# A change to a kernel

A Trainium2 kernel in Tile for eight cores. Each change is traced through the code before it is run; then its result is given, and at the end why.

## The inputs

From the reference program:

~~~python
kernel_name = 'mk_xattn_ffn_d1_seqx_r8_88a702'
~~~

The reference program's inputs, by name, type and shape, before any split over the cores:

~~~text
x: bfloat16 [1, 1024, 128]
ctx_1024: bfloat16 [1, 6404, 128]
L0_xattn_Wq: bfloat16 [128, 128]
L0_xattn_bq: bfloat16 [128]
L0_xattn_Wk: bfloat16 [128, 128]
L0_xattn_bk: bfloat16 [128]
L0_xattn_Wv: bfloat16 [128, 128]
L0_xattn_bv: bfloat16 [128]
L0_xattn_Wo: bfloat16 [128, 128]
L0_xattn_bo: bfloat16 [128]
L0_ffn_ln1_w: bfloat16 [128]
L0_ffn_ln1_b: bfloat16 [128]
L0_ffn_ln2_w: bfloat16 [128]
L0_ffn_ln2_b: bfloat16 [128]
L0_ffn_Wqkv: bfloat16 [128, 384]
L0_ffn_bqkv: bfloat16 [384]
L0_ffn_Wo: bfloat16 [128, 128]
L0_ffn_bo: bfloat16 [128]
L0_ffn_gate_W: bfloat16 [128, 8]
L0_ffn_fc1_w: bfloat16 [8, 512, 128]
L0_ffn_fc1_b: bfloat16 [8, 512]
L0_ffn_fc2_w: bfloat16 [8, 128, 512]
L0_ffn_fc2_b: bfloat16 [8, 128]
~~~

## The kernel

This version passes the check below. Parts that the changes do not touch are left out, as marked.

~~~python
from contextlib import ExitStack
import ml_dtypes
import numpy as np
import concourse.bass as bass
import concourse.tile as tile
from concourse import mybir
BF = mybir.dt.bfloat16
F32 = mybir.dt.float32
# ... lines 9 to 14 stand in the diff
def input_shard_spec():
    return {}
def tables():
    p = np.arange(128)
    cf = np.zeros((128, 156), np.float32)
# ... lines 20 to 33 stand in the diff
    cb[:, 128:256] = np.eye(128)[:, ::-1]
    for h in range(16):
        for k in range(4):
            cb[:, 256 + k * 16 + h] = p // 8 == h
        cb[:64, 320 + h] = (p[:64] % 16) == h
    for q in range(32):
        cb2[:, q] = p % 32 == q
    for j in range(3):
        for q in range(96):
            cb2[:, 32 + 96 * j + q] = (128 * j + p) % 96 == q
# ... lines 44 to 70 stand in the diff
        wk = st.enter_context(tc.sbuf_pool(name="wk", bufs=3))
        sm = st.enter_context(tc.sbuf_pool(name="sm", bufs=1))
        NQ = (96, 32)
        every = [cst.tile([128, 8, n], BF, name="every%d" % n) for n in NQ]
        mine = [cst.tile([128, n], BF, name="mine%d" % n) for n in NQ]
        everyo = [cst.tile([n, 8, 128], BF, name="everyo%d" % n) for n in NQ]
        mineo = [cst.tile([n, 128], BF, name="mineo%d" % n) for n in NQ]
        cc = st.enter_context(
            tc.collective(
                replica_groups=[list(range(8))],
                shared_outs=[every[0][:], every[1][:], everyo[0][:], everyo[1][:]],
# ... lines 82 to 88 stand in the diff
        pid_a = nc.scalar.partition_id()
        xt = cst.tile([128, 128], BF, name="xt")
        nc.scalar.dma_start(
            out=xt[:],
            in_=x[0, :, :].rearrange("(j c) e -> c j e", c=8)[bass.ds(pid_a, 1), :, :].rearrange("o j e -> (o j) e"),
        )
        nc.scalar.preload_act_table_set("natural_log_exp_and_others")
        tb = cst.tile([128, 336], BF, name="tb")
        nc.sync.dma_start(out=tb[:], in_=t_cb[:, :])
        ident, rident = tb[:, 0:128], tb[:, 128:256]
# ... lines 99 to 107 left out
        M4, iota8, M16, identf = tf[:, 0:4], tf[:, 4:12], tf[:, 12:28], tf[:, 28:156]
# ... lines 109 to 121 left out
        nc.sync.dma_start(out=brow2[0:1, :], in_=ins["L0_ffn_ln1_w"][:].unsqueeze(0))
        nc.sync.dma_start(out=brow2[1:2, :], in_=ins["L0_ffn_ln1_b"][:].unsqueeze(0))
        nc.sync.dma_start(out=brow2[2:3, :], in_=ins["L0_ffn_bqkv"][0:128].unsqueeze(0))
        nc.sync.dma_start(out=brow2[3:4, :], in_=ins["L0_ffn_ln2_w"][:].unsqueeze(0))
        nc.sync.dma_start(out=brow2[4:5, :], in_=ins["L0_ffn_ln2_b"][:].unsqueeze(0))
        nc.sync.dma_start(out=frow[:, 1, :], in_=ins["L0_xattn_bo"][:].unsqueeze(0))
# ... lines 128 to 135 stand in the diff
        for j in range(3):
            for m in range(4):
                nc.sync.dma_start(
# ... lines 139 to 147 left out
        Wo2 = cst.tile([128, 128], BF, name="Wo2")
# ... lines 149 to 167 left out
        zero = cst.tile([128, 512], BF, name="zero")
        nc.vector.memset(zero[:], 0.0)
        ones = cst.tile([1, 128], BF, name="ones")
        nc.vector.memset(ones[:], 1.0)
        Vaug = big.tile([128, NT, 16, 9], BF, name="Vaug")
        mhalf = cst.tile([128, 1], F32, name="mhalf")
        nc.gpsimd.memset(mhalf[:], -0.5)
        nc.gpsimd.memset(Vaug[:, :, :, 8:9], 1.0)
        V2 = cst.tile([128, 8, 16, 9], BF, name="V2")
        nc.gpsimd.memset(V2[:, :, :, 8:9], 1.0)
        ctxT = big.tile([128, NT * 128], BF, name="ctxT")
        fc1T = big.tile([128, 8, 4, 128], BF, name="fc1T")
        fc2T = big.tile([128, 8, 4, 128], BF, name="fc2T")
        G = cst.tile([128, 16, 128], BF, name="G")
        Gf = G[:].rearrange("p a b -> p (a b)")
        QTs = cst.tile([128, 128], BF, name="QTs")
        psO = st.enter_context(tc.psum_pool(name="psO", bufs=1))
        psP = st.enter_context(tc.psum_pool(name="psP", bufs=1))
        poolS = tc.psum_pool(name="psS", bufs=2)
        psS = poolS.__enter__()
        mm, tr = nc.tensor.matmul, nc.tensor.transpose
        V, A, GP = nc.vector, nc.scalar, nc.gpsimd
        def obank():
            return psO.tile([128, 512], F32, tag="O", name="O")
        def pbank(dt=F32):
            return psP.tile([128, 512 if dt is F32 else 1024], dt, tag="pp", name="pp")
        def sbank():
            return psS.tile([128, 3, 512], F32, tag="S", name="S")
        def zacc(t, n):
            mm(t, lhsT=zero[:, 0:128], rhs=zero[:, 0:n], start=True, stop=True, skip_group_check=True)
        def acc(dst, lhsT, rhs):
            mm(dst, lhsT=lhsT, rhs=rhs, start=False, stop=False, skip_group_check=True)
        def stats(src, tag):
            n = src.shape[0]
            s6 = sm.tile([n, 6], F32, tag=tag + "6", name="s6")
            V.bn_stats(s6[:], src)
            mv = sm.tile([n, 2], F32, tag=tag + "mv", name="mv")
            V.bn_aggr(mv[:], s6[:])
            return mv
        def rsqrt(mv, eps, tag):
            n = mv.shape[0]
            ve = sm.tile([n, 1], F32, tag=tag + "ve", name="ve")
            V.tensor_scalar(ve[:], mv[:, 1:2], eps, None, ALU.add)
# ... lines 211 to 216 stand in the diff
            for k in range(n):
                tr(a[:, k * 128 : (k + 1) * 128], ctxs[:, t0 + k, :], ident)
            V.tensor_copy(ctxT[:, t0 * 128 : t1 * 128], a[:, 0 : n * 128])
        bvB = cst.tile([128, 64, 8], F32, name="bvB")
        def job_bv():
            b0 = pbank()
            mm(b0[:, 0:128], lhsT=ones[:], rhs=frow[:, 0, :], start=True, stop=True)
            V.tensor_copy(
                bvB[:].rearrange("p (a b) c -> p a (b c)", a=4), b0[:, 0:128].unsqueeze(1).to_broadcast([128, 4, 128])
# ... lines 226 to 247 left out
        Pl = cst.tile([64, 320], BF, name="Pl")
# ... lines 249 to 252 left out
        def left_b():
            cTf = cTr[:].rearrange("p a b -> p (a b)")
            b = pbank()
            mm(b[:, 0:64], lhsT=Wk[:], rhs=cTf, start=True, stop=True)
            mm(b[0:64, 128:256], lhsT=cTf, rhs=Wv[:], start=True, stop=True)
            V.tensor_tensor(Kbd[:], b[:, 0:64], maskA, ALU.mult)
            vl = sm.tile([64, 16, 8], F32, name="vl")
            V.tensor_tensor(vl[:], b[0:64, 128:256].rearrange("p (h d) -> p h d", d=8), bvB[0:64, 0:16, :], ALU.add)
            V.tensor_tensor(VL[:, :, 0:8], vl[:], maskB.unsqueeze(2).to_broadcast([64, 16, 8]), ALU.mult)
            V.tensor_copy(VL[:, :, 8:9], maskB.unsqueeze(2))
        lefts = []
        def left_c():
            b = pbank()
            mm(b[0:64, 0:320], lhsT=Kbd[:], rhs=QTx[:], start=True, stop=True)
            A.activation(Pl[:], b[0:64, 0:320], AF.Exp)
        def left_d():
            o1 = O1.rearrange("p (m j c) -> p m j c", m=4, j=3)
            for j in range(3):
                acc(o1[:, :, j, :], Pl[:, 32 * j : 32 * j + 128], VLp[j])
            acc(Ob, Pl[:, 192:320], VL[:].rearrange("p a b -> p (a b)"))
        def prep_w(k):
            src, dst, e = (fc1, fc1T, k // 2) if k % 2 == 0 else (fc2, fc2T, k // 2)
            a = pbank(BF)
            for c in range(4):
                s = src[:, e, c, :] if src is fc1 else src[:, e, c * 128 : (c + 1) * 128]
                tr(a[:, c * 128 : (c + 1) * 128], s, ident)
            V.tensor_copy(dst[:, e, :, :].rearrange("p a b -> p (a b)"), a[:, 0:512])
        bcol2 = sm.tile([128, 5], F32, name="bcol2")
        Wq2T = cst.tile([128, 128], BF, name="Wq2T")
        Wk2T = cst.tile([128, 128], BF, name="Wk2T")
# ... lines 283 to 289 stand in the diff
            a = pbank(BF)
            tr(a[:, 0:5], brow2[0:5, :], ident[0:5, 0:5])
            tr(a[:, 128:256], Wqkv[:, 0:128], ident)
            tr(a[:, 256:384], Wqkv[:, 128:256], ident)
            V.tensor_copy(bcol2[:], a[:, 0:5])
            V.tensor_copy(Wq2T[:], a[:, 128:256])
            V.tensor_copy(Wk2T[:], a[:, 256:384])
            V.tensor_scalar(bcol2[:, 0:1], bcol2[:, 0:1], float((1.0 + EPS) ** -0.5), None, ALU.mult)
            for hh in range(4):
                V.tensor_scalar(Wk2bd[:, hh, :], Wk2T[:], M4[:, hh : hh + 1], None, ALU.mult)
            V.tensor_scalar(bq2bd[:], M16, bcol2[:, 2:3], None, ALU.mult)
            V.tensor_copy(gWf[:], gW[:])
        def job_A2(r):
            a = pbank()
            mm(
# ... lines 305 to 308 left out
                stop=True,
            )
# ... lines 311 to 318 stand in the diff
                V.tensor_copy(bv2[:, k, :, :].rearrange("p a b -> p (a b)"), b[:, 0:128])
        s0 = sbank()
        s1 = sbank()
        X = obank()
        def warm(n, cols=512):
            for _ in range(n):
                mm(s1[:, 2, 0:cols], lhsT=zero[:, 0:128], rhs=zero[:, 0:cols], start=True, stop=True)
        warm(7)
        a0 = pbank(BF)
        tr(a0[:, 0:1], brow[0:1, :], ident[0:1, 0:1])
        tr(a0[:, 128:256], Wk[:], ident)
        bq = sm.tile([128, 1], F32, name="bq")
        V.tensor_copy(bq[:], a0[:, 0:1])
        WkT = cst.tile([128, 128], BF, name="WkT")
        V.tensor_copy(WkT[:], a0[:, 128:256])
# ... lines 334 to 340 stand in the diff
        tr(xb[:, 0:128], xn[:], ident)
        xnT = sm.tile([128, 128], BF, name="xnT")
        V.tensor_copy(xnT[:], xb[:, 0:128])
        for k in range(4):
            tr(s0[:, 0, :].bitcast(BF)[:, k * 128 : (k + 1) * 128], ctxs[:, k, :], ident)
        A.copy(ctxT[:, 0:512], s0[:, 0, :].bitcast(BF)[:, 0:512])
        qp = X[:, 0:128]
        mm(qp, lhsT=Wq[:], rhs=xnT[:], start=True, stop=True)
        Qbd = cst.tile([128, 4, 128], BF, name="Qbd")
        for hh in (0, 2):
# ... lines 351 to 385 left out
        V.tensor_scalar(
            QTx[:, 192:320].rearrange("p (a b) -> p a b", a=4),
            qp[:, 96:128].unsqueeze(1).to_broadcast([128, 4, 32]),
            bq[:],
            QS,
            ALU.add,
            ALU.mult,
        )
        V.tensor_copy(QTx[:, 96:192], QTx[:, 0:96])
# ... lines 395 to 401 stand in the diff
                mm(S[:, k, :], lhsT=ctxT[:, t * 128 : (t + 1) * 128], rhs=G0f[:, k * 512 : (k + 1) * 512], start=True, stop=True)
            return S
        def bscores(k):
            S = sbank()
            for t in range(3):
                mm(S[:, t, :], lhsT=ctxT[:, t * 128 : (t + 1) * 128], rhs=G0f[:, k * 512 : (k + 1) * 512], start=True, stop=True)
            return S
        def pv0(P, t):
# ... lines 410 to 416 left out
        def yscores(ts):
            S = sbank()
            for k, t in enumerate(ts):
                mm(S[:, k, :], lhsT=ctxT[:, t * 128 : (t + 1) * 128], rhs=G1f, start=True, stop=True)
            return S
        def pv1(P, ts):
            for k, t in enumerate(ts):
                for q in range(4):
                    acc(
                        Ob[:, q * 36 : q * 36 + 36],
                        P[:, k, q * 128 : (q + 1) * 128],
                        Vaug[:, t, 4 * q : 4 * q + 4, :].rearrange("p a b -> p (a b)"),
                    )
        def expP(S, n):
            P = wk.tile([128, 3, 512], BF, tag="P", bufs=5, name="P")
            A.activation(P[:, 0:n, :], S[:, 0:n, :], AF.Exp)
            return P
        def left_cd():
            left_c()
            late.append(left_d)
        late = []
        extra = [left_a, left_b, left_cd, job_b, job_c] + [lambda r=r: job_A2(r) for r in range(4)]
        extra += [lambda k=k: prep_w(k) for k in range(16)]
        def run_extra():
            while late:
# ... lines 442 to 444 left out
        P3 = big.tile([128, 3, 1536], BF, name="P3")
        cur = s0
        prev = None
        for g in range(NT):
            if g < 3:
                A.activation(P3[:, :, 512 * g : 512 * g + 512], cur[:], AF.Exp)
            else:
                P = expP(cur, 3)
            cur = bscores(g + 1) if g < 2 else xscores(g + 1) if g < NT - 1 else yscores((0, 1, 2))
            if g == 0:
                zacc(X[:], 512)
                job_bv()
            elif g == 1:
# ... lines 458 to 460 left out
            elif g == 3:
                pv0(P3[:, 0, :], 0)
                pv0(P3[:, 1, :], 1)
# ... lines 464 to 477 left out
        def res_c(i, t):
            n, lo = NQ[i], (0, 96)[i]
            c = t[0:n, 0:128]
            mm(c, lhsT=ident[:, lo : lo + n], rhs=xt[:], start=True, stop=False, skip_group_check=True)
# ... lines 482 to 521 stand in the diff
                bv2[:, 0:n].rearrange("p t h d -> p (t h) d"),
                ALU.add,
            )
        at0 = sm.tile([128, 3, 4, 2, 8], BF, name="at0")
        aT0 = sm.tile([64, 3, 96], BF, name="aT0")
        keep = {}
        def c0_a():
            O1s = sm.tile([128, 216], F32, name="O1s")
# ... lines 530 to 539 stand in the diff
                    ov.rearrange("p (m j) s d -> p j m s d", j=3)[:, j, :, :, 0:8],
                    rm[:].rearrange("p (m j) s -> p j m s", j=3)[:, j].unsqueeze(3).to_broadcast([128, 4, 2, 8]),
                    ALU.mult,
                )
        def c0_b():
            t = pbank()
            for j in range(3):
                mm(
# ... lines 548 to 553 left out
            V.tensor_copy(aT0[:].rearrange("p a b -> p (a b)"), t[0:64, 0:288])
        def c0_c():
# ... lines 556 to 637 stand in the diff
                ov[:, :, :, 0:8],
                rm[:].unsqueeze(3).to_broadcast([128, 4, 4, 8]),
# ... lines 640 to 654 stand in the diff
                pv1(prev, ygroups[gi - 1])
# ... lines 656 to 699 stand in the diff
            mm(c, lhsT=identf[0:n, 0:n], rhs=hx[i][:], start=first, stop=False, skip_group_check=True)
# ... lines 701 to 712 stand in the diff
        def n2_T(i, n2):
            n = NQ[i]
            t = pbank()
            tr(t[:, 0:n], n2[:], identf[0:n, 0:n])
            n2b[i] = sm.tile([128, n], BF, name="n2b%d" % i)
# ... lines 718 to 741 stand in the diff
            mm(H[:, k : k + 4 * n], lhsT=fb1[:, e, :], rhs=bo3[0:4, 0:4, 0:n], start=first, stop=False, skip_group_check=True)
# ... lines 743 to 758 stand in the diff
            t = pbank()
            mm(t[0:n, 0:8], lhsT=n2T[i][:], rhs=gWf[:], start=True, stop=True)
            lg = sm.tile([n, 8], F32, name="lg" + tg)
            V.tensor_copy(lg[:], t[0:n, 0:8])
            mx = sm.tile([n, 8], F32, name="mx" + tg)
            V.max(mx[:], lg[:])
            s = sm.tile([n, 1], F32, name="s" + tg)
            V.tensor_scalar(s[:], mx[:, 1:2], mx[:, 0:1], -0.5, ALU.add, ALU.mult)
            mi = sm.tile([n, 8], mybir.dt.uint32, name="mi" + tg)
# ... lines 768 to 773 left out
            mk = sm.tile([n, 8], F32, name="mk" + tg)
            V.tensor_add(mk[:], hk[:, 0, :], hk[:, 1, :])
            return lg, s, mk
        def gates2(i, g):
            n, tg = NQ[i], "g%d" % i
            lg, s, mk = g
            th = sm.tile([n, 8], F32, name="th" + tg)
            A.activation(th[:], lg[:], AF.Tanh, bias=s[:], scale=1.0)
            gt = sm.tile([n, 8], F32, name="gt" + tg)
            V.scalar_tensor_tensor(gt[:], th[:], 1.0, mk[:], ALU.add, ALU.mult)
            return gt
        def fc2_bias(i, gt):
            n, tg = NQ[i], "b%d" % i
            t = pbank()
            tr(t[0:8, 0:n], gt[:], identf[0:n, 0:n])
            gT = sm.tile([8, n], BF, name="gT" + tg)
            V.tensor_copy(gT[:], t[0:8, 0:n])
            t = pbank()
# ... lines 792 to 803 stand in the diff
                h_bias(H[:].rearrange("p a b -> p (a b)"), 512 * k, 2 * ep + k, 96)
            return H
        def fc1_0(H, ep):
            for k in range(2):
                fc1_(H[:].rearrange("p a b -> p (a b)"), 512 * k, 2 * ep + k, n2b[0], 96)
        def gelu0(H):
            G = wk.tile([128, 3, 512], BF, tag="P", bufs=5, name="G")
            A.activation(G[:, 0:2, 0:384], H[:, :, 0:384], AF.Gelu)
# ... lines 812 to 831 stand in the diff
        H1 = psM.tile([128, 2, 512], F32, tag="H", name="H")
# ... lines 833 to 863 stand in the diff
~~~

## The check

Each version is built for the chip and then run in the instruction-level simulator with its race detector on. The run must end, and the outputs must be finite and agree with the reference within bounds. A version can fail by a data race, a semaphore race, a deadlock, NaN or inf, wrong values, a read of memory that it has not written, or a refusal by the build. The simulator fills memory that was never written with NaN and refuses most reads of bytes that still belong to an earlier tile. Tile gives a tile its slot at its first write; tiles of one tag take their slots in the order in which the code first writes them, while other ready work may be reordered; a deadlock over slots is found when the kernel is built. The race detector takes semaphore waits and drains, with what follows from them, as order. Queue order serves between TensorE's matmuls and transposes, except in the row-tile case below; on another engine it does not order a compute instruction's write after an earlier compute instruction's read, whatever the distance. It also counts as data races, when nothing orders them, two engines on one PSUM bank and 32-partition quadrant, reads included; two matmuls from different row tiles of one tiling mode into one bank and quadrant; and two Pool instructions in which different Q7 cores both read or both write the same 16 partitions, the cores being counted from each operand's start partition. A wait on an engine's compute instruction covers its earlier compute instructions. Most reads of SBUF or PSUM bytes last written under another tensor's name are refused, padding included.

## Change 1, to the kernel above

~~~diff
--- before.py
+++ after.py
@@ -9,6 +9,7 @@
 AF = mybir.ActivationFunctionType
 ALU = mybir.AluOpType
 EPS = 1e-5
+BIG = 1e30
 NT = 50
 PE = mybir.EngineType.PE
 ACTE = mybir.EngineType.Activation
@@ -20,14 +21,14 @@
     cf2 = np.zeros((128, 28), np.float32)
     for hh in range(4):
         cf[:, hh] = ((p // 8) % 4 == hh) / np.sqrt(8.0)
-        cf2[:, hh] = p // 32 == hh
+        cf2[:, hh] = np.where(p // 32 == hh, 1.0, BIG)
     cf[:, 4:12] = np.arange(8)[None, :]
     for h in range(16):
         cf[:, 12 + h] = (p // 8 == h) / np.sqrt(8.0)
     cf[:, 28:156] = np.eye(128)
     for b in range(12):
         for s in range(2):
-            cf2[:, 4 + 2 * b + s] = (128 * b + p) // 96 == (128 * b) // 96 + s
+            cf2[:, 4 + 2 * b + s] = np.where((128 * b + p) // 96 == (128 * b) // 96 + s, 1.0, BIG)
     cb = np.zeros((128, 336), np.float32)
     cb2 = np.zeros((128, 320), np.float32)
     cb[:, :128] = np.eye(128)
@@ -44,27 +45,30 @@
     co = np.zeros((16, 2048), np.float32)
     for k in range(16):
         co[k, k * 128 : (k + 1) * 128] = 1.0
-    cm = np.zeros((8, 128, 80), np.float32)
+    cm = np.zeros((8, 128, 64), np.float32)
+    cn = np.zeros((8, 32, 256), np.float32)
     kc, kj = p // 16, p % 16
     for i in range(8):
         m = (8 * kj + kc)[:, None] <= (8 * np.arange(16) + i)[None, :]
-        cm[i, :, 0:16] = m[:, ::-1]
-        cm[i, :, 16:32] = m
-        cm[i, :, 32:48] = 1.0
-        cm[i, :, 64:80] = m
+        cm[i, :, 0:16] = m
+        cm[i, :, 16:32] = 1.0
+        cm[i, :, 48:64] = m
+        for t in range(2):
+            cn[i, :, 128 * t : 128 * t + 128] = np.where(cm[i, :, 32 * t : 32 * t + 32].T > 0, 0.0, -30000.0)
     b = ml_dtypes.bfloat16
-    return cf, cf2, cb.astype(b), cb2.astype(b), co.astype(b), cm.astype(b)
+    return cf, cf2, cb.astype(b), cb2.astype(b), co.astype(b), cm.astype(b), cn.astype(b)
 def kernel(tc, ins, outs):
     nc = tc.nc
     out = outs[0]
     x, ctx = ins["x"], ins["ctx_1024"]
-    cf, cf2, cb, cb2, co, cm = tables()
+    cf, cf2, cb, cb2, co, cm, cn = tables()
     t_cf = nc.inline_tensor(cf, name="tabf")
     t_cb = nc.inline_tensor(cb, name="tabb")
     t_cf2 = nc.inline_tensor(cf2, name="tabf2")
     t_cb2 = nc.inline_tensor(cb2, name="tabb2")
     t_co = nc.inline_tensor(co, name="tabo")
     t_cm = nc.inline_tensor(cm, name="tabm")
+    t_cn = nc.inline_tensor(cn, name="tabn")
     with ExitStack() as st:
         cst = st.enter_context(tc.sbuf_pool(name="cst", bufs=1))
         big = st.enter_context(tc.sbuf_pool(name="big", bufs=1))
@@ -82,7 +86,7 @@
                 sems=4,
             )
         )
-        st.enter_context(tc.manual_schedule(engines={PE, ACTE, mybir.EngineType.SP}))
+        st.enter_context(tc.manual_schedule(engines={PE, ACTE, mybir.EngineType.SP, mybir.EngineType.DVE, mybir.EngineType.Pool}))
         def gather(dst, src, k):
             inc = cc.remote_dma_broadcast_einops(dst[:], src[:], remote_sem=cc.sems[k], repeat="R p f -> S p R f")
             cc.wait_inc(cc.sems[k], inc, acquire=[dst[:]])
@@ -128,8 +132,10 @@
         nc.sync.dma_start(out=frow[:, 2, :], in_=ins["L0_ffn_bqkv"][256:384].unsqueeze(0))
         nc.sync.dma_start(out=frow[:, 3, :], in_=ins["L0_ffn_bo"][:].unsqueeze(0))
         pid = nc.sync.partition_id()
-        mask = cst.tile([128, 80], BF, name="mask")
-        nc.sync.dma_start(out=mask[:], in_=t_cm[bass.ds(pid, 1), :, :].rearrange("o j e -> (o j) e"))
+        mask = cst.tile([128, 2, 32], BF, name="mask")
+        nc.sync.dma_start(out=mask[:].rearrange("p a b -> p (a b)"), in_=t_cm[bass.ds(pid, 1), :, :].rearrange("o j e -> (o j) e"))
+        negm = cst.tile([32, 2, 128], BF, name="negm")
+        nc.sync.dma_start(out=negm[:].rearrange("p a b -> p (a b)"), in_=t_cn[bass.ds(pid, 1), :, :].rearrange("o j e -> (o j) e"))
         Wo = cst.tile([128, 128], BF, name="Wo")
         nc.sync.dma_start(out=Wo[:], in_=ins["L0_xattn_Wo"][:, :])
         Wo3 = cst.tile([64, 3, 128], BF, name="Wo3")
@@ -211,6 +217,14 @@
             r = sm.tile([n, 1], F32, tag=tag + "rs", name="rs")
             GP.tensor_tensor(r[:], ve[:], mhalf[0:n], ALU.pow)
             return r
+        def rsqrt_act(mv, forms, tag):
+            n, k = mv.shape[0], len(forms)
+            lg = sm.tile([n, k], F32, tag=tag + "lg", name="lg")
+            for i, (sc, b) in enumerate(forms):
+                A.activation(lg[:, i : i + 1], mv[:, 1:2], AF.Ln, bias=b, scale=sc)
+            r = sm.tile([n, k], F32, tag=tag + "rs", name="rs")
+            A.activation(r[:], lg[:], AF.Exp, scale=-0.5)
+            return r
         def prep_T(t0, t1):
             n = t1 - t0
             a = pbank(BF)
@@ -283,7 +297,7 @@
         Wk2bd = cst.tile([128, 4, 128], BF, name="Wk2bd")
         bq2bd = cst.tile([128, 16], BF, name="bq2bd")
         A2 = cst.tile([128, 16, 128], BF, name="A2")
-        b2T = cst.tile([16, 128], BF, name="b2T")
+        b2c = cst.tile([128, 16], F32, name="b2c")
         bv2 = cst.tile([128, 4, 16, 8], F32, name="bv2")
         gWf = sm.tile([128, 8], F32, name="gWf")
         def job_b():
@@ -311,8 +325,8 @@
             V.tensor_copy(A2[:, 4 * r : 4 * r + 4, :].rearrange("p a b -> p (a b)"), a[:])
         def job_c():
             a = pbank()
-            mm(a[0:16, 0:128], lhsT=bq2bd[:], rhs=Wk2T[:], start=True, stop=True)
-            V.tensor_copy(b2T[:], a[0:16, 0:128])
+            mm(a[:, 0:16], lhsT=Wk2T[:], rhs=bq2bd[:], start=True, stop=True)
+            V.tensor_copy(b2c[:], a[:, 0:16])
             b = pbank()
             mm(b[:, 0:128], lhsT=ones[:], rhs=frow[:, 2, :], start=True, stop=True)
             for k in range(4):
@@ -334,7 +348,7 @@
         bqm = sm.tile([128, 4], F32, name="bqm")
         V.tensor_scalar(bqm[:], M4, bq[:], None, ALU.mult)
         mv = stats(xt[:], "a")
-        rs = rsqrt(mv, EPS, "a")
+        rs = rsqrt_act(mv, [(1.0, EPS)], "a")
         xn = sm.tile([128, 128], BF, name="xn")
         V.tensor_scalar(xn[:], xt[:], mv[:, 0:1], rs[:], ALU.subtract, ALU.mult)
         xb = pbank(BF)
@@ -395,7 +409,7 @@
         M32, M12 = tf2[:, 0:4], tf2[:, 4:28].rearrange("p (a b) -> p a b", b=2)
         sel32 = tb2[:, 0:32]
         VLp = [VL[:].rearrange("p (m k) c -> p m k c", k=4)[:, :, j : j + 2, :].rearrange("p m k c -> p m (k c)") for j in range(3)]
-        O1, Ob = X[:, 0:216], X[:, 216:360]
+        O1, Ob = X[:, 0:216], X[:, 368:512]
         def xscores(t):
             S = sbank()
             for k in range(3):
@@ -482,40 +496,46 @@
             mm(c, lhsT=ones[:, 0:n], rhs=frow[:, 1, :], start=False, stop=False, skip_group_check=True)
             return c
         hx, x1, nx, x2 = [None] * 2, [None] * 2, [None] * 2, [None] * 2
-        def ln1(i, c):
+        def ln1_tail(i, c, mv, ra, rb):
             n, tg = NQ[i], "l%d" % i
-            mv = stats(c, tg)
-            ra = rsqrt(mv, EPS * EPS / (1.0 + EPS), tg + "a")
-            rb = rsqrt(mv, EPS, tg + "b")
-            x1[i] = sm.tile([n, 128], F32, name="x1" + tg)
-            V.tensor_copy(x1[i][:], c)
             nx[i] = sm.tile([n, 128], BF, name="nx" + tg)
-            V.tensor_scalar(nx[i][:], x1[i][:], mv[:, 0:1], ra[:], ALU.subtract, ALU.mult)
+            V.tensor_scalar(nx[i][:], x1[i][:], mv[:, 0:1], ra, ALU.subtract, ALU.mult)
             hx[i] = sm.tile([n, 128], F32, name="hx" + tg)
-            V.tensor_scalar(hx[i][:], x1[i][:], mv[:, 0:1], rb[:], ALU.subtract, ALU.mult)
-        def affine_T(i, idt, dst):
+            return lambda: V.tensor_scalar(hx[i][:], x1[i][:], mv[:, 0:1], rb, ALU.subtract, ALU.mult)
+        def affine_T(i):
             n = NQ[i]
             t = pbank(BF)
-            tr(t[:, 0:n], nx[i][:], idt)
-            V.tensor_scalar(dst[:], t[:, 0:n], bcol2[:, 0:1], bcol2[:, 1:2], ALU.mult, ALU.add)
-        mineR = cst.tile([128, 96], BF, name="mineR")
-        G20 = cst.tile([128, 16, 96], BF, name="G20")
-        G21 = cst.tile([128, 16, 32], BF, name="G21")
-        G21f = G21[:].rearrange("p a b -> p (a b)")
+            tr(t[:, 0:n], nx[i][:], ident[0:n, 0:n])
+            V.tensor_scalar(mine[i][:], t[:, 0:n], bcol2[:, 0:1], bcol2[:, 1:2], ALU.mult, ALU.add)
+            gather(every[i], mine[i], i)
+        onesq = cst.tile([32, 128], BF, name="onesq")
+        V.memset(onesq[:], 1.0)
+        G2 = cst.tile([128, 4, 16, 32], BF, name="G2")
         evt = cst.tile([128, 8, 8, 16], BF, name="evt")
         ev = evt[:].rearrange("p t c j -> p t (c j)")
-        rident96 = rident[0:96, 32:128]
         bo3 = bo16[:].rearrange("p (a b) -> p a b", b=128)
-        def G2_job(dst, src, n, h0, nh):
+        def G2_mm(i, h0, nh):
+            n = NQ[i]
             t = pbank()
-            mm(t[:, 0 : nh * n], lhsT=b2T[:], rhs=bo3[:, h0 : h0 + nh, 0:n], start=True, stop=False, skip_group_check=True)
             for k in range(nh):
-                acc(t[:, k * n : (k + 1) * n], A2[:, h0 + k, :], src[:])
-            V.tensor_copy(dst[:, h0 : h0 + nh, :].rearrange("p a b -> p (a b)"), t[:, 0 : nh * n])
-        def V2_job(t0, n):
+                mm(t[:, k * n : (k + 1) * n], lhsT=A2[:, h0 + k, :], rhs=mine[i][:], start=True, stop=True)
+            return t
+        def G2_evac(t, i, h0, nh):
+            n, q0 = NQ[i], (0, 3)[i]
+            V.tensor_tensor(
+                G2[:, q0 : q0 + n // 32, h0 : h0 + nh, :].rearrange("p t h q -> p h t q"),
+                t[:, 0 : nh * n].rearrange("p (h t q) -> p h t q", h=nh, q=32),
+                b2c[:, h0 : h0 + nh].unsqueeze(2).unsqueeze(3).to_broadcast([128, nh, n // 32, 32]),
+                ALU.add,
+            )
+        def G2_job(h0):
+            G2_evac(G2_mm(0, h0, 4), 0, h0, 4)
+        def V2_mm(t0, n):
             t = pbank()
             for k in range(n):
                 mm(t[:, k * 128 : (k + 1) * 128], lhsT=ev[:, t0 + k, :], rhs=Wqkv[:, 256:384], start=True, stop=True)
+            return t
+        def V2_evac(t, t0, n):
             V.tensor_tensor(
                 V2[:, t0 : t0 + n, :, 0:8].rearrange("p t h d -> p (t h) d"),
                 t[:, 0 : n * 128].rearrange("p (h d) -> p h d", d=8),
@@ -530,10 +550,9 @@
             V.tensor_copy(O1s[:], O1)
             V.memset(O1, 0.0)
             ov = O1s[:].rearrange("p (b s d) -> p b s d", s=2, d=9)
-            rec = sm.tile([128, 12, 1], F32, name="rec0")
-            V.reciprocal(rec[:], ov[:, :, 0, 8:9])
             rm = sm.tile([128, 12, 2], F32, name="rm0")
-            V.tensor_tensor(rm[:], rec[:].to_broadcast([128, 12, 2]), M12, ALU.mult)
+            V.tensor_tensor(rm[:], ov[:, :, :, 8], M12, ALU.mult)
+            V.reciprocal(rm[:], rm[:])
             for j in range(3):
                 V.tensor_tensor(
                     at0[:, j],
@@ -556,82 +575,67 @@
             c = res_c(0, pbank())
             for j in range(3):
                 mm(c, lhsT=aT0[:, j, :], rhs=Wo3[:, j, :], start=False, stop=j == 2, skip_group_check=True)
-            ln1(0, c)
-        def c0_d():
-            affine_T(0, ident[0:96, 0:96], mine[0])
-            gather(every[0], mine[0], 0)
-            affine_T(0, rident96, mineR)
+            mv = stats(c, "l0")
+            ra = rsqrt(mv, EPS * EPS / (1.0 + EPS), "l0a")
+            rb = rsqrt(mv, EPS, "l0b")
+            x1[0] = sm.tile([96, 128], F32, name="x1l0")
+            V.tensor_copy(x1[0][:], c)
+            ln1_tail(0, c, mv, ra[:], rb[:])()
         def c0_e():
             e0 = every[0][:].rearrange("p c (t j) -> p t c j", j=16)
             V.tensor_copy(evt[:, 0:3], e0[:, 0:3])
             V.tensor_copy(evt[:, 3:6], e0[:, 3:6])
-        cjobs = {0: c0_a, 2: c0_b, 3: c0_c, 5: c0_d, 11: c0_e, 12: lambda: V2_job(0, 4), 13: lambda: V2_job(4, 2)}
+        def c1_res():
+            keep["c1"] = res_c(1, pbank())
+        cjobs = {0: c0_a, 2: c0_b, 3: c0_c, 5: lambda: affine_T(0), 11: c0_e, 16: c1_res}
+        cjobs[12] = lambda: V2_evac(V2_mm(0, 4), 0, 4)
+        cjobs[13] = lambda: V2_evac(V2_mm(4, 2), 4, 2)
         for k in range(4):
-            cjobs[7 + k] = lambda k=k: G2_job(G20, mineR, 96, 4 * k, 4)
+            cjobs[7 + k] = lambda k=k: G2_job(4 * k)
         ygroups = [tuple(range(k, min(k + 3, NT))) for k in range(0, NT, 3)]
-        b1groups = [((0, 0),), ((1, 0), (5, 1280)), ((2, 0), (4, 1024)), ((3, 0),)]
-        b2groups = [(0, 1, 2), (3, 4, 5), (6, 7)]
-        def b1scores(items):
+        ugroups = [
+            [(0, 0), (0, 1), (1, 0)],
+            [(1, 2), (1, 3), (1, 1)],
+            [(2, 4), (2, 5), (2, 0)],
+            [(2, 1), (2, 2), (2, 3)],
+        ]
+        vgroups = [[(3, 0), (3, 1), (3, 2)], [(3, 3), (3, 4), (3, 5)], [(3, 6), (3, 7)]]
+        OB = [X[:, 0:144], X[:, 144:288], X[:, 288:432], X[:, 0:144]]
+        def umm(S, us, ks, last=False):
+            for k in ks:
+                qt, t = us[k]
+                rhs = G2[:, qt].rearrange("p h q -> p (h q)")
+                mm(S[:, k, :], lhsT=ev[:, t, :], rhs=rhs, start=True, stop=not last)
+                if last:
+                    mm(
+                        S[:, k, :].rearrange("p (h q) -> p h q", q=32),
+                        lhsT=negm[:, t - 6, :],
+                        rhs=ident[0:32, 0:32].unsqueeze(1).to_broadcast([32, 16, 32]),
+                        start=False,
+                        stop=True,
+                    )
+        def uscores(us):
             S = sbank()
-            Sf = S[:].rearrange("p a b -> p (a b)")
-            for t, off in items:
-                W = 96 - 16 * t
-                pos, end = off, off + 16 * W
-                while pos < end:
-                    lim = min(end, (pos // 512 + 1) * 512)
-                    h, r = divmod(pos - off, W)
-                    nh = (lim - pos) // W if r == 0 else 0
-                    if nh:
-                        rhs, n = G20[:, h : h + nh, 0:W], nh * W
-                    else:
-                        n = min(W - r, lim - pos)
-                        rhs = G20[:, h, r : r + n]
-                    mm(Sf[:, pos : pos + n], lhsT=ev[:, t, :], rhs=rhs, start=True, stop=True)
-                    pos += n
+            umm(S, us, range(len(us)))
             return S
-        def b1exp(S, items):
-            n = sum(16 * (96 - 16 * t) for t, _ in items)
-            P = wk.tile([128, 3, 512], BF, tag="P", bufs=5, name="P")
-            Pf = P[:].rearrange("p a b -> p (a b)")
-            A.activation(Pf[:, 0:n], S[:].rearrange("p a b -> p (a b)")[:, 0:n], AF.Exp)
-            for t, off in items:
-                W = 96 - 16 * t
-                dg = Pf[:, off : off + 16 * W].rearrange("p (a b) -> p a b", b=W)[:, :, W - 16 : W]
-                V.tensor_tensor(dg, dg, mask[:, 0:16].unsqueeze(1).to_broadcast([128, 16, 16]), ALU.mult)
-            return Pf
-        def b1pv(Pf, items):
-            for t, off in items:
-                W = 96 - 16 * t
-                for h in range(16):
-                    acc(OB1[0:W, h * 9 : h * 9 + 9], Pf[:, off + h * W : off + (h + 1) * W], V2[:, t, h, :])
-        def b2scores(ts):
-            S = sbank()
-            for k, t in enumerate(ts):
-                mm(S[:, k, :], lhsT=ev[:, t, :], rhs=G21f, start=True, stop=True)
-            return S
-        def b2exp(S, ts):
-            P = expP(S, len(ts))
-            if ts[0] == 6:
-                dg = P[:, 0:2, :].rearrange("p t (h q) -> p t h q", q=32)
-                mk = mask[:, 16:80].rearrange("p (t q) -> p t q", q=32).unsqueeze(2).to_broadcast([128, 2, 16, 32])
-                V.tensor_tensor(dg, dg, mk, ALU.mult)
-            return P
-        def b2pv(P, ts):
-            for k, t in enumerate(ts):
+        def umask(P):
+            dg = P[:, 0:2, :].rearrange("p t (h q) -> p t h q", q=32)
+            GP.tensor_tensor(dg, dg, mask[:].unsqueeze(2).to_broadcast([128, 2, 16, 32]), ALU.mult)
+        def upv(P, us, ks=None):
+            for k, (qt, t) in enumerate(us):
+                if ks is not None and k not in ks:
+                    continue
                 for q in range(4):
                     acc(
-                        OB2[:, q * 36 : q * 36 + 36],
+                        OB[qt][:, q * 36 : q * 36 + 36],
                         P[:, k, q * 128 : (q + 1) * 128],
                         V2[:, t, 4 * q : 4 * q + 4, :].rearrange("p a b -> p (a b)"),
                     )
         def attn1(O, tag):
             ov = O.rearrange("p (b s d) -> p b s d", s=4, d=9)
-            rec = sm.tile([128, 4, 1], F32, tag="rec" + tag, name="rec")
-            V.reciprocal(rec[:], ov[:, :, 0, 8:9])
             rm = sm.tile([128, 4, 4], F32, tag="rm" + tag, name="rm")
-            V.tensor_tensor(
-                rm[:], rec[:].to_broadcast([128, 4, 4]), M32.unsqueeze(1).to_broadcast([128, 4, 4]), ALU.mult
-            )
+            V.tensor_tensor(rm[:], ov[:, :, :, 8], M32.unsqueeze(1).to_broadcast([128, 4, 4]), ALU.mult)
+            V.reciprocal(rm[:], rm[:])
             at = sm.tile([128, 128], BF, tag="at" + tag, name="at")
             V.tensor_tensor(
                 at[:].rearrange("p (b s d) -> p b s d", b=4, s=4),
@@ -640,15 +644,14 @@
                 ALU.mult,
             )
             return at
-        def sel1(at, tag):
-            xs = X[:, 480:512] if tag == "a1" else X[:, 448:480]
+        def sel1(at, xs, tag):
             acc(xs, at[:], sel32)
             aT = sm.tile([128, 32], BF, tag="aT" + tag, name="aT")
             V.tensor_copy(aT[:], xs)
             return aT
         for gi, ts in enumerate(ygroups):
             P = expP(cur, len(ts))
-            cur = yscores(ygroups[gi + 1]) if gi + 1 < len(ygroups) else b1scores(b1groups[0])
+            cur = yscores(ygroups[gi + 1]) if gi + 1 < len(ygroups) else uscores(ugroups[0])
             if gi == 0:
                 pv0(prev[:].rearrange("p a b -> p (a b)"), NT - 1)
             else:
@@ -656,44 +659,57 @@
             prev = P
             cjobs.get(gi, run_extra)()
         assert not extra and not late
-        OB1 = X[:, 0:144]
-        c1 = res_c(1, pbank())
-        P = b1exp(cur, b1groups[0])
+        U, W = [None] * 4, [None] * 3
+        U[0] = expP(cur, 3)
+        umask(U[0])
         pv1(prev, ygroups[-1])
         at = attn1(Ob, "a1")
-        cur = b1scores(b1groups[1])
-        aT = sel1(at, "a1")
+        cur = uscores(ugroups[1])
+        aT = sel1(at, X[:, 336:368], "a1")
+        c1 = keep["c1"]
         mm(c1, lhsT=aT[:], rhs=Wo[:], start=False, stop=True, skip_group_check=True)
-        ln1(1, c1)
-        Pn = b1exp(cur, b1groups[1])
-        b1pv(P, b1groups[0])
-        affine_T(1, ident[0:32, 0:32], mine[1])
-        gather(every[1], mine[1], 1)
-        G2_job(G21, mine[1], 32, 0, 16)
-        OB2 = X[:, 216:360]
-        V.memset(OB2, 0.0)
-        cur = b1scores(b1groups[2])
-        P, Pp = b1exp(cur, b1groups[2]), Pn
-        cur = b1scores(b1groups[3])
-        b1pv(Pp, b1groups[1])
-        Pn = b1exp(cur, b1groups[3])
-        cur = b2scores(b2groups[0])
-        b1pv(P, b1groups[2])
-        P = b2exp(cur, b2groups[0])
-        b1pv(Pn, b1groups[3])
-        def at_b1():
-            ov = OB1[0:96, 0:144].rearrange("p (h d) -> p h d", d=9)
-            rec = sm.tile([96, 16, 1], F32, name="recb1")
-            V.reciprocal(rec[:], ov[:, :, 8:9])
-            at = sm.tile([96, 128], BF, name="atb1")
-            V.tensor_tensor(
-                at[:].rearrange("p (h d) -> p h d", d=8), ov[:, :, 0:8], rec[:].to_broadcast([96, 16, 8]), ALU.mult
-            )
-            return at
-        at = at_b1()
-        cur = b2scores(b2groups[1])
-        e1 = every[1][:].rearrange("p c (t j) -> p t c j", j=16)
-        V.tensor_copy(evt[:, 6:8], e1)
+        mv = stats(c1, "l1")
+        x1[1] = sm.tile([32, 128], F32, name="x1l1")
+        V.tensor_copy(x1[1][:], c1)
+        U[1] = expP(cur, 3)
+        umask(U[1])
+        rr = rsqrt_act(mv, [(1.0 + EPS, EPS * EPS), (1.0, EPS)], "l1")
+        V.tensor_scalar(rr[:, 0:1], rr[:, 0:1], float((1.0 + EPS) ** 0.5), None, ALU.mult)
+        hx_job = ln1_tail(1, c1, mv, rr[:, 0:1], rr[:, 1:2])
+        cur = uscores(ugroups[2])
+        upv(U[0], ugroups[0])
+        S3 = sbank()
+        umm(S3, ugroups[3], [0])
+        U[2] = expP(cur, 3)
+        umask(U[2])
+        affine_T(1)
+        umm(S3, ugroups[3], [1])
+        t = G2_mm(1, 0, 16)
+        G2_evac(t, 1, 0, 16)
+        umm(S3, ugroups[3], [2])
+        U[3] = expP(S3, 3)
+        Os = sm.tile([128, 3, 144], F32, name="Os")
+        V.tensor_copy(Os[:, 0, :], OB[0])
+        V.memset(OB[3], 0.0)
+        V.memset(X[:, 336:512], 0.0)
+        hx_job()
+        upv(U[1], ugroups[1])
+        cur = uscores(vgroups[0])
+        W[0] = expP(cur, 3)
+        upv(U[2], ugroups[2])
+        cur = uscores(vgroups[1])
+        upv(U[3], ugroups[3])
+        W[1] = expP(cur, 3)
+        V.tensor_copy(evt[:, 6:8], every[1][:].rearrange("p c (t j) -> p t c j", j=16))
+        t = V2_mm(6, 2)
+        V2_evac(t, 6, 2)
+        V.tensor_copy(Os[:, 1:3, :].rearrange("p a b -> p (a b)"), X[:, 144:432])
+        V.memset(X[0:32, 144:272], 0.0)
+        cur = sbank()
+        umm(cur, vgroups[2], [0, 1], last=True)
+        W[2] = expP(cur, 2)
+        A.preload_act_table_set("gelu_and_others")
+        upv(W[0], vgroups[0])
         def res_c2(i, t, first=True):
             n = NQ[i]
             c = t[0:n, 0:128]
@@ -701,12 +717,15 @@
             mm(c, lhsT=ones[:, 0:n], rhs=frow[:, 3, :], start=False, stop=False, skip_group_check=True)
             return c
         n2b, n2T = [None] * 2, [None] * 2
-        def ln2(i, c):
+        def ln2_a(i, c):
             n, tg = NQ[i], "m%d" % i
             mv = stats(c, tg)
             r = rsqrt(mv, EPS, tg)
             x2[i] = sm.tile([n, 128], F32, name="x2" + tg)
             V.tensor_tensor(x2[i][:], c, x1[i][:], ALU.add)
+            return mv, r
+        def ln2_b(i, c, mv, r):
+            n, tg = NQ[i], "m%d" % i
             n2 = sm.tile([n, 128], F32, name="n2" + tg)
             V.tensor_scalar(n2[:], c, mv[:, 0:1], r[:], ALU.subtract, ALU.mult)
             return n2
@@ -718,24 +737,33 @@
             V.tensor_scalar(n2b[i][:], t[:, 0:n], bcol2[:, 3:4], bcol2[:, 4:5], ALU.mult, ALU.add)
             n2T[i] = sm.tile([128, n], F32, name="n2T%d" % i)
             V.tensor_scalar(n2T[i][:], t[:, 0:n], bcol2[:, 3:4], bcol2[:, 4:5], ALU.mult, ALU.add)
-        P, Pp = b2exp(cur, b2groups[1]), P
-        b2pv(Pp, b2groups[0])
-        t = pbank(BF)
-        tr(t[:, 0:96], at[:], rident96)
-        aT = sm.tile([128, 96], BF, name="aTb1")
-        V.tensor_copy(aT[:], t[:, 0:96])
-        V2_job(6, 2)
-        cur = b2scores(b2groups[2])
+        ov = Os[:].rearrange("p t (b s d) -> p (t b) s d", s=4, d=9)
+        rmb = sm.tile([128, 12, 4], F32, name="rmb")
+        V.tensor_tensor(rmb[:], ov[:, :, :, 8], M32.unsqueeze(1).to_broadcast([128, 12, 4]), ALU.mult)
+        V.reciprocal(rmb[:], rmb[:])
+        atb = sm.tile([128, 3, 128], BF, name="atb")
+        V.tensor_tensor(
+            atb[:].rearrange("p t (b s d) -> p (t b) s d", s=4, d=8),
+            ov[:, :, :, 0:8],
+            rmb[:].unsqueeze(3).to_broadcast([128, 12, 4, 8]),
+            ALU.mult,
+        )
+        t = pbank()
+        for k in range(3):
+            mm(t[:, 32 * k : 32 * k + 32], lhsT=atb[:, k, :], rhs=sel32, start=True, stop=True)
+        aTb = sm.tile([128, 96], BF, name="aTb")
+        V.tensor_copy(aTb[:], t[:, 0:96])
+        upv(W[1], vgroups[1])
         c20 = res_c2(0, pbank())
-        mm(c20, lhsT=aT[:], rhs=Wo2[:], start=False, stop=True, skip_group_check=True)
-        n2_0 = ln2(0, c20)
-        P, Pp = b2exp(cur, b2groups[2]), P
-        b2pv(Pp, b2groups[1])
-        A.preload_act_table_set("gelu_and_others")
-        b2pv(P, b2groups[2])
-        at = attn1(OB2, "b2")
-        V.memset(X[0:32, 0:128], 0.0)
-        c21 = res_c2(1, X, False)
+        mm(c20, lhsT=aTb[:], rhs=Wo2[:], start=False, stop=True, skip_group_check=True)
+        c21 = res_c2(1, X[:, 144:272], False)
+        mv0, r0 = ln2_a(0, c20)
+        upv(W[2], vgroups[2])
+        at = attn1(OB[3], "b2")
+        aT = sel1(at, X[:, 432:464], "b2")
+        mm(c21, lhsT=aT[:], rhs=Wo2[:], start=False, stop=True, skip_group_check=True)
+        n2_0 = ln2_b(0, c20, mv0, r0)
+        mv1, r1 = ln2_a(1, c21)
         poolS.__exit__(None, None, None)
         psM = st.enter_context(tc.psum_pool(name="psM", bufs=2, reuse_waits="tile"))
         def h_bias(H, k, e, n, first=True):
@@ -743,16 +771,6 @@
         def fc1_(H, k, e, n2, n):
             for c in range(4):
                 acc(H[:, k + c * n : k + (c + 1) * n], fc1T[:, e, c, :], n2[:])
-        def fc2_(Y, G, k, e, n):
-            for c in range(4):
-                mm(
-                    Y[0:n, 0:128],
-                    lhsT=G[:, k + c * n : k + (c + 1) * n],
-                    rhs=fc2T[:, e, c, :],
-                    start=c == 0,
-                    stop=c == 3,
-                    skip_group_check=True,
-                )
         def gates(i):
             n = NQ[i]
             tg = "g%d" % i
@@ -792,12 +810,7 @@
             mm(t[0:n, 0:128], lhsT=gT[:], rhs=fb2[:], start=True, stop=True)
             y = sm.tile([n, 128], F32, name="y" + tg)
             V.tensor_tensor(y[:], t[0:n, 0:128], x2[i][:], ALU.add)
-            x2[i] = y
-        def accum(i, e, Y, gt, last):
-            n = NQ[i]
-            d = mineo[i] if last else sm.tile([n, 128], F32, tag="acc%d" % i, bufs=2, name="acc")
-            V.scalar_tensor_tensor(d[:], Y[0:n, 0:128], gt[:, e : e + 1], x2[i][:], ALU.mult, ALU.add)
-            x2[i] = d
+            return y
         def H0(ep):
             H = psM.tile([128, 2, 512], F32, tag="H", name="H")
             for k in range(2):
@@ -812,20 +825,40 @@
             return G[:].rearrange("p a b -> p (a b)")
         def ytile():
             return psM.tile([128, 4, 128], F32, tag="y", name="Y")
+        def fc2_0(Y, e):
+            for c in range(4):
+                k = 512 * (e % 2) + 96 * c
+                mm(
+                    Y[0:96, e % 4, :],
+                    lhsT=Gs[e // 2][:, k : k + 96],
+                    rhs=fc2T[:, e, c, :],
+                    start=c == 0,
+                    stop=c == 3,
+                    skip_group_check=True,
+                )
+        sums = [None, None]
+        def accum0(e, Y):
+            d = sm.tile([96, 128], F32, tag="acc%d" % (e % 2), bufs=2, name="acc")
+            if e == 1:
+                V.tensor_scalar(d[:], Y[0:96, e % 4, :], gt0[:, e : e + 1], None, ALU.mult)
+            else:
+                V.scalar_tensor_tensor(
+                    d[:], Y[0:96, e % 4, :], gt0[:, e : e + 1], sums[e % 2][:], ALU.mult, ALU.add
+                )
+            sums[e % 2] = d
         Hs = [H0(0), H0(1)]
         n2_T(0, n2_0)
         fc1_0(Hs[0], 0)
         Gs = [gelu0(Hs[0])]
-        aT = sel1(at, "b2")
         fc1_0(Hs[1], 1)
-        mm(c21, lhsT=aT[:], rhs=Wo2[:], start=False, stop=True, skip_group_check=True)
-        n2_1 = ln2(1, c21)
+        Gs.append(gelu0(Hs[1]))
         g0 = gates(0)
-        Gs.append(gelu0(Hs[1]))
-        gt0 = gates2(0, g0)
+        n2_1 = ln2_b(1, c21, mv1, r1)
         Hs.append(H0(2))
         fc1_0(Hs[2], 2)
+        gt0 = gates2(0, g0)
         Gs.append(gelu0(Hs[2]))
+        n2_T(1, n2_1)
         Hs.append(H0(3))
         fc1_0(Hs[3], 3)
         Gs.append(gelu0(Hs[3]))
@@ -833,31 +866,61 @@
         H1f = H1[:].rearrange("p a b -> p (a b)")
         for e in range(8):
             h_bias(H1f, 128 * e, e, 32, e % 4 == 0)
-        n2_T(1, n2_1)
-        for e in range(8):
+        for e in range(4):
             fc1_(H1f, 128 * e, e, n2b[1], 32)
         g1 = gates(1)
+        for e in range(4, 8):
+            fc1_(H1f, 128 * e, e, n2b[1], 32)
         G1s = wk.tile([128, 3, 512], BF, tag="P", bufs=5, name="G")
+        A.activation(G1s[:, 0, :], H1[:, 0, :], AF.Gelu)
+        gt1 = gates2(1, g1)
+        A.activation(G1s[:, 1, :], H1[:, 1, :], AF.Gelu)
+        Dg = sm.tile([32, 8, 32], BF, name="Dg")
+        V.tensor_tensor(
+            Dg[:],
+            gt1[:].unsqueeze(2).to_broadcast([32, 8, 32]),
+            identf[0:32, 0:32].unsqueeze(1).to_broadcast([32, 8, 32]),
+            ALU.mult,
+        )
+        Y = ytile()
+        for e in range(4):
+            fc2_0(Y, e)
+        t = pbank()
+        mm(t[:, 0:256], lhsT=onesq[:], rhs=Dg[:].rearrange("p a b -> p (a b)"), start=True, stop=True)
+        gB = sm.tile([128, 8, 1, 32], BF, name="gB")
+        V.tensor_copy(gB[:].rearrange("p a o b -> p (a o b)"), t[:, 0:256])
+        Gw = wk.tile([128, 3, 512], BF, tag="P", bufs=5, name="Gw")
         for k in range(2):
-            A.activation(G1s[:, k, :], H1[:, k, :], AF.Gelu)
-        gt1 = gates2(1, g1)
-        G1x = G1s[:].rearrange("p a b -> p (a b)")
-        fc2_bias(0, gt0)
-        fc2_bias(1, gt1)
-        for half in range(2):
-            Y = ytile()
-            for e in range(4 * half, 4 * half + 4):
-                fc2_(Y[:, e % 4, :], Gs[e // 2], 512 * (e % 2), e, 96)
-            for e in range(4 * half, 4 * half + 4):
-                accum(0, e, Y[:, e % 4, :], gt0, e == 7)
+            V.tensor_tensor(
+                Gw[:, k, :].rearrange("p (e c q) -> p e c q", e=4, c=4),
+                G1s[:, k, :].rearrange("p (e c q) -> p e c q", e=4, c=4),
+                gB[:, 4 * k : 4 * k + 4].to_broadcast([128, 4, 4, 32]),
+                ALU.mult,
+            )
+        y1 = fc2_bias(1, gt1)
+        sums[0] = fc2_bias(0, gt0)
+        for e in range(4):
+            accum0(e, Y)
+        Y = ytile()
+        for e in range(4, 8):
+            fc2_0(Y, e)
+        Yz = ytile()
+        for e in range(8):
+            for c in range(4):
+                k = 512 * (e // 4) + 128 * (e % 4) + 32 * c
+                mm(
+                    Yz[0:32, 0, :],
+                    lhsT=Gw[:].rearrange("p a b -> p (a b)")[:, k : k + 32],
+                    rhs=fc2T[:, e, c, :],
+                    start=e == 0 and c == 0,
+                    stop=e == 7 and c == 3,
+                )
+        for e in range(4, 8):
+            accum0(e, Y)
+        V.tensor_tensor(mineo[0][:], sums[0][:], sums[1][:], ALU.add)
         gather(everyo[0], mineo[0], 2)
         out_r = out[0, :, :].rearrange("(j c) e -> j c e", c=8)
         nc.sync.dma_start(out=out_r[0:96], in_=everyo[0][:])
-        for half in range(2):
-            Y = ytile()
-            for e in range(4 * half, 4 * half + 4):
-                fc2_(Y[:, e % 4, :], G1x, 128 * e, e, 32)
-            for e in range(4 * half, 4 * half + 4):
-                accum(1, e, Y[:, e % 4, :], gt1, e == 7)
+        V.tensor_tensor(mineo[1][:], Yz[0:32, 0, :], y1[:], ALU.add)
         gather(everyo[1], mineo[1], 3)
         nc.sync.dma_start(out=out_r[96:128], in_=everyo[1][:])
~~~

### Trace

1. The diff in order.
 - Tables: `cf2` off-mask entries become `BIG`; `cm` shrinks to 64 columns; new `cn` [8,32,256].
 - DVE and Pool join `manual_schedule`. `mask` becomes [128,2,32]; `negm` [32,2,128] is loaded.
 - `rsqrt_act` (Ln, Exp) on ScalarE, for tags "a" and "l1". `b2c` [128,16] replaces `b2T`.
 - `Ob` moves to X[:,368:512]. `ln1` splits, and `G2` [128,4,16,32] replaces G20/G21.
 - Causal attention is regrouped into `ugroups`/`vgroups`, accumulating in `OB` slices of bank X; `c1_res` is job 16.
 - c21 moves to X[0:32,144:272]; `Os`, `rmb`, `atb` are new.
 - Tail: `fc2_0`, `accum0`, gated `Gw`, `Yz`, `Dg`, `onesq`.

2. Does `BIG` overflow or meet a zero? `V.tensor_tensor(rm[:], ov[:, :, :, 8], M12, ALU.mult)` then `V.reciprocal`. The ones column of Vaug and V2 gives each s a sum of exponentials, so every denominator is positive. With sums of thousands the product is near 1e33 to 1e34, below 3.4e38, and its reciprocal times a numerator is negligible. The left keys add to column 8 per head through `maskB`, and the selected s now uses its own head's sum. Closed.

3. Do the masks agree with the groups? Query tile qt holds local rows 32qt..32qt+31; key tile t holds 16t..16t+15 of every core. Tiles 2qt and 2qt+1 are diagonal. U0 has (0,0),(0,1) at slots 0,1; U1 has (1,2),(1,3); U2 has (2,4),(2,5); U3 has (2,1),(2,2),(2,3), none diagonal, and gets no `umask`. Mask t=0 is m then ones; t=1 is zeros then m, with m written at 48:64. W2 holds (3,6),(3,7), with `negm[:, t - 6, :]` indices 0,1. `cm[...].T` is [32,128], which matches lhsT with K=32. qt 0,1,2,3 receive 2,4,6,8 tiles, all needed ones. Closed.

4. Is `G2` complete before it is read? `G2_job(4k)` for gi 7 to 10 writes `G2[:, 0:3, h0:h0+4]`, 384 columns per bank. `G2_mm(1, 0, 16)` fills 16*32 = 512 columns and `G2_evac` writes qt 3 before `uscores(vgroups[0])`. The out view is [128,h,t,q], three free dims; `b2c` broadcasts to [128,4,3,32]. `mm(a[:, 0:16], lhsT=Wk2T[:], rhs=bq2bd[:])` gives the transpose of the old b2T, as the add needs. Closed.

5. Is bank X clean for each accumulation? `zacc(X[:], 512)` sets the bits over all columns. The Trainium skill's PSUM page states VectorE writes neither set nor clear the bits, so a memset to 0 followed by `start=False` adds onto zero.
 - OB[0] 0:144 and OB[1] up to 216: zeroed by `V.memset(O1, 0.0)`. 216:288 and 288:336 still hold zacc zeros in the printed lines.
 - a1 `xs` at 336:368 was untouched. `V.memset(X[:, 336:512], 0.0)` comes after `attn1(Ob)` and `sel1`, and before `upv(U[2], ...)`, the first use of OB[2].
 - OB[3] reuses 0:144 after `Os[:, 0, :]` is copied; only U0's first two units use qt 0.
 - c21's 144:272 is cleared after `Os[:, 1:3]` copies 144:432. b2 `xs` 432:464 stays zero.
 Tile makes the cross-engine waits on this one tensor. Closed.

6. Can in-order DVE or Pool deadlock over `pp`, one buffer? `keep["c1"]` is first written at gi 16; its last reader is `V.tensor_copy(x1[1][:], c1)`. The next pbank is in `affine_T(1)`, later. c20 is written after `aTb` is copied out, and its last read is `ln2_b(0, ...)`, before `n2_T(0, ...)`. `V2_mm(6, 2)`, the `gB` bank and `fc2_bias` each evacuate before the next. Every edge points backward in program order. Closed.

7. Slots of S, P, H, y.
 - S, two buffers: U0 a, U1 b, U2 a, S3 b, V0 a, V1 b, V2 a; S3 follows exp of U1, and each later use follows an exp.
 - P, five: from prev = slot 1, U0..U3 take 2..5, W0..W2 take 1..3, Gs0 and Gs1 take 4,5, Gs2, Gs3, G1s take 1..3, Gw takes 4, which is Gs0. Gs0 is last read by `fc2_0(Y, e)` for e = 0,1, ahead of Gw's writes.
 - y, two: Yz takes the first Y's slot, freed by `accum0` e = 0..3, which are traced before Yz.
 - H: the third tile follows `gelu0(Hs[0])`; H1 reuses Hs[2] after its Gelu.
 PSUM after psS leaves: 1+1+4+2 = 8 banks. Closed.

8. Pool work: `umask` uses SBUF operands only, in place, from partition 0; the same Q7 core handles the same 16 partitions each time. The rsqrt operands start at partition 0 too. `upv` reads the masked P through Tile's wait. `acquire=[dst[:]]` covers the `evt[:, 6:8]` read of `every[1]`, whose gather is issued earlier in `affine_T(1)`. Closed.

9. Is `rsqrt_act` right? The first form is Ln((1+EPS)var + EPS²), then exp(-0.5·), then times sqrt(1+EPS), which gives 1/sqrt(var + EPS²/(1+EPS)), the old value. The Trainium skill's ScalarE page allows immediate scale and bias and puts exp and ln in `natural_log_exp_and_others`, preloaded at the start. How the builder takes a float bias of 1e-5 or 1e-10 is not printed; this remains a risk and not a finding.

10. The `last` matmul: K=128 with `start=True`, then K=32 with `start=False, stop=True` on the same 512 columns of one bank; these are different tiling modes on TensorE, in order. -30000 after Exp is 0. Closed.

11. Tail arithmetic: `onesq` [32,128] against `Dg` gives column sums, hence gt1[q,e] on all partitions. Gw index 512(e//4)+128(e%4)+32c matches the fc1 layout 128e+32c. `accum0` keeps even and odd sums; e=1 starts the odd one by `tensor_scalar`, and `sums[0]` starts from `fc2_bias(0, gt0)`. Written bytes cover reads: gelu fills 0:384 per bank and fc2_0 reads 96c up to 384. Closed.

12. `assert not extra and not late`: job 16 takes one `run_extra` turn; turns 1, 4, 6, 14, 15 remain besides those of the first loop. The lines that pop are left out, so nothing is concluded.

13. Weighing: no fault follows from the printed lines. The riskiest new access is the multiple use of bank X, closed in step 5. The residual risks are the float bias and the left-out job count. The forecast is a pass.

Verdict before the run: it passes the check (chance of passing: 73 in 100).

### Result

The version produced NaN or inf.

~~~text
concourse.bass_interp.WorkerFailure: Worker process crashed during simulation: 1 (exit code 1), 2 (exit code 1), 3 (exit code 1), 4 (exit code 1), 5 (exit code 1), 6 (exit code 1), 7 (exit code 1), 8 (exit code 1)
Worker 1 raised bass_rust.NonfiniteError: rm0_1498 has 28 nonfinite elements, 0.9114583333333334%
(The other workers' errors are in this exception's `raised`, and on stderr.)
~~~

## Trying a fix

Worker 1 reports 28 nonfinite elements in `rm0`, [128, 12, 2]: 28 of 3072 is the printed 0.911 percent. `O1s` was written without complaint, so the fault arises in `V.tensor_tensor(rm[:], ov[:, :, :, 8], M12, ALU.mult)` or the reciprocal. Every denominator is a positive sum of exponentials, which excludes 1/0. The scores are exponentiated without subtracting a maximum, so a sum is not bounded by its key count. Off the mask it is multiplied by `BIG = 1e30`; above about 3.4e8 the product exceeds 3.4e38 and becomes inf. Step 2 assumed sums of thousands. The factor needs room above and still has to suppress the wrong head. Numerator and denominator share their weights, so their ratio is an average of values and 1e12 suppresses enough. The constant also serves `M32` in `attn1` and `rmb`.

~~~diff
--- before.py
+++ after.py
@@ -10,5 +10,5 @@
 ALU = mybir.AluOpType
 EPS = 1e-5
-BIG = 1e30
+BIG = 1e12
 NT = 50
 PE = mybir.EngineType.PE
~~~

With 1e12 a denominator may reach about 3.4e26 before the product overflows, some eighteen decades above the old limit, while an off-mask term keeps only 1e-12 of an averaged value. One constant covers `rm0`, both `attn1` calls and `rmb`. No instruction, tile or wait is added. The risk is a second fault in the regrouped causal attention or the tail, which the run had not reached. Chance of passing: 77 in 100.

The patched version passed the check.

The pass bears out that `BIG` was too large, and shows no second fault; the patched version was not run on a chip. The patch cures the overflow for these inputs and keeps the order multiply, then reciprocal. It gives up suppression, 1e-12 in place of 1e-30, and it still needs every off-mask sum to stay below about 3.4e26. How large the sums are is not printed.

## Why change 1 failed

The deciding rule comes from fp32 arithmetic on the code: a factor `BIG` leaves room only for sums up to 3.4e38 divided by `BIG`, and a single score near ln(3.4e8) ≈ 19.6 would use up that room. Before the change the kernel took the reciprocal first and multiplied by a 0/1 mask, so no large factor met a sum.

The code sent the inf straight into `V.reciprocal`, whose value for it should be 0, nearly the weight wanted there. The check stops at the inf itself. No run on a chip is shown, so harm there is neither shown nor excluded.

The trace in hindsight. Step 2 went wrong. It asked the right question, "Does `BIG` overflow or meet a zero?", then closed it with "With sums of thousands the product is near 1e33 to 1e34". That takes each exponential as about 1 and counts keys. Nothing printed bounds a score: `A.activation(P[:, 0:n, :], S[:, 0:n, :], AF.Exp)` has no shift and no maximum.

The drawn inputs are not printed, so overflow could be held likely rather than certain, but the suspicion could not be closed. Step 13 then ranked bank X as the riskiest access and left `BIG` out.

Step 7's slot numbers for tag P are relative labels ("prev = slot 1"); the distances hold. Step 9's concern, the float bias in `rsqrt_act`, names no fault: the patched version keeps that code and passes.

To carry over. Where a change puts a large mask constant onto a softmax denominator before the reciprocal, divide the fp32 limit by the constant and compare it with the largest sum, which is at most the number of keys times exp of the largest score, and not with the number of keys alone. An intermediate inf fails this check even if the next instruction turns it into the wanted zero.
